# A change to a kernel

A Trainium2 kernel in raw Bass. Each change is traced through the code before it is run; then its result is given, and at the end why.

## The inputs

From the reference program:

~~~python
kernel_name = 'mk_vit_tower_postln_d2_tok_img768_r4_195dc9'
~~~

The reference program's inputs, by name, type and shape:

~~~text
x: float32 [8, 3, 128, 128]
L0_tok_w_patch: float32 [768, 192]
L0_tok_b_patch: float32 [192]
L0_tok_g1: float32 [192]
L0_tok_beta1: float32 [192]
L0_tok_w_qkv: float32 [192, 2304]
L0_tok_w_out: float32 [768, 192]
L0_tok_b_out: float32 [192]
L0_tok_g2: float32 [192]
L0_tok_beta2: float32 [192]
L0_tok_w_ff1: float32 [192, 768]
L0_tok_b_ff1: float32 [768]
L0_tok_w_ff2: float32 [768, 192]
L0_tok_b_ff2: float32 [192]
L0_attn_wq: float32 [4, 192, 192]
L0_attn_wk: float32 [4, 192, 192]
L0_attn_wv: float32 [4, 192, 192]
L0_attn_wo: float32 [4, 192, 192]
L0_attn_w_gate: float32 [192, 768]
L0_attn_w_up: float32 [192, 768]
L0_ffn_v_w: float32 [192]
L0_ffn_v_b: float32 []
L0_ffn_gate_w: float32 [192, 8]
L0_ffn_gate_b: float32 [8]
L0_ffn_w1: float32 [8, 192, 768]
L0_ffn_b1: float32 [8, 768]
L0_ffn_w2: float32 [8, 768, 192]
L0_ffn_b2: float32 [8, 192]
L0_ffn_out_w: float32 [2, 192]
L0_ffn_out_b: float32 [192]
L0_ffn_bk_scale: float32 [192]
L1_attn_log_slope: float32 [12]
L1_attn_Wq: float32 [192, 192]
L1_attn_Wk: float32 [192, 192]
L1_attn_Wv: float32 [192, 192]
L1_attn_Wo: float32 [192, 192]
L1_attn_Wg1: float32 [192, 16]
L1_attn_Wg2: float32 [16, 192]
L1_attn_ln_w: float32 [192]
L1_attn_ln_b: float32 [192]
L1_ffn_moe0_W1: float32 [192, 768]
L1_ffn_moe0_b1: float32 [768]
L1_ffn_moe0_W2: float32 [768, 192]
L1_ffn_moe0_b2: float32 [192]
L1_ffn_A1_W: float32 [5, 192, 768]
L1_ffn_A1_b: float32 [5, 768]
L1_ffn_A2_W: float32 [5, 768, 192]
L1_ffn_A2_b: float32 [5, 192]
L1_ffn_G_W: float32 [6, 192, 2]
L1_ffn_mids: int32 [64]
~~~

## The kernel

This version passes the check below. Parts that the changes do not touch are left out, as marked.

~~~python
from contextlib import ExitStack
import numpy as np
import concourse.bass as bass
from concourse import mybir
F32 = mybir.dt.float32
I32 = mybir.dt.int32
F32R = mybir.dt.float32r
ALU = mybir.AluOpType
ACT = mybir.ActivationFunctionType
AX = mybir.AxisListType
P = 128
B, C, IMG, PATCH = 8, 3, 128, 16
GRID = IMG // PATCH
S = GRID * GRID
T = B * S
NT = T // P
D = 192
DB = D - P
CH = ((0, P), (P, DB))
H = 12
PAIRS = H // 2
DH0 = 64
DH = D // H
MLP = 768
NF = MLP // P
EA = 4
EM = 8
NCLS = 6
NC = NCLS * B
EPS = 1e-5
NEG = -1e30
QK = ((0, 0, P, 0), (1, 0, P, P), (0, P, DB, 2 * P), (1, P, DB, 2 * P + DB))
R_FF1, R_MOE, R_M0, R_A1, R_LNA, R_LNB = 0, NF, NF * 9, NF * 10, NF * 15, NF * 15 + 4
NROWS = R_LNB + 4
WT_BANK = (2, 2, 0, 0)
TURN_OF = {1: 1, 2: 2, 3: 4, 4: 5, 5: 6}
def vit_tower(nc, a, out):
    ctx = ExitStack()
    with ctx:
        def sb(name, shape, dt=F32):
            return ctx.enter_context(nc.sbuf_tensor(name, shape, dt))
        def sem(name):
            return ctx.enter_context(nc.semaphore(name))
        def carve(region):
            at = [0]
            def take(*dims, rows=P):
                n = int(np.prod(dims))
                v = region[0:rows, at[0]:at[0] + n]
                at[0] += n
                assert at[0] <= region.shape[1], at[0]
                names = ["a", "b", "c", "d", "e"][:len(dims)]
                if len(dims) > 1:
                    v = v.rearrange(f"p ({' '.join(names)}) -> p {' '.join(names)}", **dict(zip(names, dims)))
                return v
            return take
        ps = ctx.enter_context(nc.psum_tensor("ps", [P, 8, 512], F32))
# ... lines 57 to 68 left out
        par_i = sb("par_i", [P, 1], I32)
        parity = sb("parity", [P, 2])
# ... lines 71 to 75 left out
        dist = sb("dist", [P, S])
# ... lines 77 to 120 left out
        NSLOT = 3
# ... lines 122 to 124 left out
        HALF = 2 * 12 * D
# ... lines 126 to 133 left out
            def __init__(self, v, n, tokens=False):
                self.high, self.low, self.both = (v[:, k * n:(k + 1) * n] for k in range(3))
                self.lowB = v[:, 3 * n:4 * n] if tokens else None
# ... lines 137 to 151 left out
        wg2 = take(D)
# ... lines 153 to 162 left out
        g1T = take(T)
# ... lines 164 to 233 left out
        def col(i):
            return colc[:, i:i + 1]
        def two(bank):
            return ps[:, bank:bank + 2, 0:2 * D]
        def two_t(bank, i):
            return ps[:, bank + i // 2, (i % 2) * D:(i % 2) * D + D]
        def pairs_of(x):
            return x.rearrange("p (a b) d -> p a (b d)", a=2)
        tok2, xn2 = pairs_of(tok[:, :, :]), pairs_of(xn[:, :, :])
        def heads_of(x, m, g):
            return x.rearrange("p (m g n) -> p m g n", m=m, g=2)[:, :, g]
        def patch_in(c, half):
            return ps[:, 2 * (c % 2) + half, :].rearrange("p (w hp ph b) -> p ph b hp w", w=4, ph=2, b=B)
        def patch_out(c, half):
            v = xpT[:, 2 * c:2 * c + 2, :].rearrange("p ph (b hp w) -> p ph b hp w", b=B, w=GRID)
            return v[:, :, :, :, 4 * half:4 * half + 4]
        def send(queue, b):
            r = S * (b % 2)
            for r0, r1 in ((2 * B, S), (NCLS, 2 * B)):
                queue.dma_start(out[b, r0:r1, :], xn[r + r0:r + r1, b // 2, :]).then_inc(s["out_done"], 16)
        block = ctx.enter_context(nc.Block())
        @block.sync
        def _(sp):
            def load(dst, src, name):
                sp.dma_start(dst, src).then_inc(s[name], 16)
# ... lines 259 to 302 left out
            load(bk3[0:3], a["bk"].partition_broadcast(3), "small_in")
            sp.wait_ge(s["consts_made"], 1)
            for x in range(5):
                g = 32 * (x % 4)
# ... lines 307 to 321 left out
            for e in range(EM):
# ... lines 323 to 330 left out
                if e == NSLOT - 1:
# ... lines 332 to 334 left out
                    for x in range(5):
                        for c, (r0, n) in enumerate(CH):
                            load(a1w[0:n, x, c], a["a1w"][x, r0:r0 + n], "a_in")
                        load(a2w[:, x], a["a2w"][x].rearrange("(f p) n -> p f n", p=P), "a_in")
                    sp.wait_ge(s["pad_made"], 4)
                    load(a1w[DB:DB + 1, :, 1, :], a["a1b"].rearrange("(o e) f -> o e f", o=1), "a_in")
            for b in range(B):
# ... lines 342 to 346 left out
        def _(pool):
            steps = [0]
            def link(ins):
                steps[0] += 1
                ins.then_inc(s["pool_step"], 1)
                pool.wait_ge(s["pool_step"], steps[0])
            told = {}
            def tell(ins, name):
                told[name] = told.get(name, 0) + 1
                ins.then_inc(s[name], 1)
                pool.wait_ge(s[name], told[name])
# ... lines 358 to 379 left out
            for v in (wqkv[DB:P, 1, 2 * H * DH0:], gw[DB:P, 1, :], vw[DB:P, 1, :], gwc[DB:P, 1, :, :],
                      wvo3[DB:P, 0, 1, :]):
                link(pool.memset(v, 0.0))
            tell(pool.memset(wvo3[DB:P, 1, 1, :], 0.0), "pad_made")
            link(pool.memset(sel, 0.0))
            link(pool.memset(selm, 0.0))
            link(pool.tensor_copy(sel[0:96, 0], ident[0:96, 0:96].rearrange("p (k n) -> p k n", k=3)))
            link(pool.tensor_copy(sel[96:P, 0, :, 0:B], ident[96:P, 96:96 + 3 * B].rearrange("p (k b) -> p k b", k=3)))
            for g in range(3):
# ... lines 389 to 391 left out
                if g < 2:
                    link(ins)
            tell(ins, "sel_made")
            lns = [0]
            def rsqrt(g, rows=P, n=2):
                lns[0] += 1
                i = slice(2 * g, 2 * g + n)
                pool.wait_ge(s["var_ready"], lns[0])
                link(pool.tensor_scalar(rstd[0:rows, i], mv[0:rows, i, 1], EPS, None, ALU.add))
                tell(pool.tensor_tensor(rstd[0:rows, i], rstd[0:rows, i], neghalf[0:rows, i], ALU.pow), "rstd_ready")
            def norm():
                rsqrt(0)
                rsqrt(1)
            def add_bias(name, n):
                pool.wait_ge(s["ln_done"], NT * n)
                if n == 1:
                    pool.wait_ge(s["bcast_in"], 6 * 16)
                for i in range(NT):
                    ins = pool.tensor_tensor(tok[:, i, :], tok[:, i, :], bc[name][:, :], ALU.add)
                tell(ins, "bias_added")
            norm()
            add_bias("b_out", 1)
            pool.wait_ge(s["raw_in"], 16 * 8)
            for c, (r0, n) in enumerate(CH):
                for e in range(EA):
                    ins = pool.tensor_copy(rawo[0:n, c, e].rearrange("p h (a d) -> p h a d", a=PAIRS),
                                           raw[0:n, c, e, 3, :].rearrange("p (a h d) -> p h a d", a=PAIRS, h=2))
            tell(ins, "rawo_done")
            pool.wait_ge(s["k0_mm"], PAIRS)
            link(pool.memset(wT[0][DB:P, 1, :], 0.0))
            tell(pool.memset(wT[1][DB:P, 1, :], 0.0), "pad_made")
            norm()
            add_bias("b_ff2", 2)
            pool.wait_ge(s["h_mm"], NF)
            link(pool.memset(wT[2][DB:P, 1, :], 0.0))
            tell(pool.memset(wT[3][DB:P, 1, :], 0.0), "pad_made")
            link(pool.memset(kbd, 0.0))
            link(pool.memset(kbdB, 0.0))
            link(pool.memset(qm[DB:P, 1], 0.0))
            link(pool.memset(vbd, 0.0))
            for k in range(2):
                for im in range(2):
                    r = slice(64 * im, 64 * im + 64)
                    ins = pool.memset(vbd[r, k, :, :, im, 2 * DH:2 * DH + 1], 1.0)
                    if (k, im) != (1, 1):
                        link(ins)
            tell(ins, "zeros_made")
            pool.wait_ge(s["decay_exp"], 1)
            for h in range(2):
                r = slice(64 * h, 64 * h + 64)
                ins = pool.affine_select(out=decay[r, 0:PAIRS], in_=decay[r, 0:PAIRS], compare_op=ALU.is_ge, fill=0.0, base=0,
                                         pattern=[[0, PAIRS], [1, S]], channel_multiplier=-1)
                if h == 0:
                    link(ins)
            tell(ins, "decay_done")
            norm()
            pool.wait_ge(s["chain_in"], 1)
            pool.dma_start(chA[0:8], vrow.rearrange("o (b n) -> o b n", n=S)).then_inc(s["rowmv_in"], 16)
            pool.dma_start(chA[8:16], vrev.rearrange("o (b n) -> o b n", n=S)).then_inc(s["rowmv_in"], 16)
            pool.wait_ge(s["gu_mm"], NT)
            pool.wait_ge(s["silu_done"], NT)
            pool.wait_ge(s["ln_done"], 3 * NT)
            tell(pool.memset(a1w[DB:P, :, 1, :], 0.0), "pad_made")
            pool.wait_ge(s["chain_in"], 2)
            pool.dma_start(chE, chS[8:16]).then_inc(s["chE_in"], 16)
            pool.wait_ge(s["feat_out"], 1)
            for k in range(2):
                pool.dma_start(frow[k:k + 1].rearrange("o (b n) -> o b n", n=S), chF[:, k, :]).then_inc(s["chF_in"], 16)
            pool.wait_ge(s["h_mm"], NF * EM)
            tell(pool.memset(vbd3, 0.0), "zeros_made")
            norm()
            pool.wait_ge(s["xT_mm"], 5)
            for i in range(NT):
                ins = pool.tensor_tensor(xn[:, i, :], xn[:, i, :], bc["ln_b"][:, :], ALU.add)
            tell(ins, "bias_added")
            norm()
            pool.wait_ge(s["y_half"], 2)
            tell(pool.memset(hcT, 0.0), "zeros_made")
            norm()
            rsqrt(0)
            rsqrt(0, 96, 1)
            rsqrt(1)
        @block.scalar
        def _(act):
            for c in range(C):
                act.wait_ge(s["xr_T"], 2 * c + 2)
                act.activation(patch_out(c, 1), patch_in(c, 1), ACT.Copy).then_inc(s["xpT_act"], 1)
            def weights_high(w, raw_w):
                act.activation(w.high, raw_w[:, 0, 0:w.high.shape[1]], ACT.Copy).then_inc(s["wx_hiA"], 1)
                act.activation(w.both, raw_w[:, 1, 0:w.high.shape[1]], ACT.Copy).then_inc(s["wx_hi"], 1)
            def heads_high(g):
                act.wait_ge(wqkv_in[g], 48)
                act.activation(heads_of(wqkx.high, 2, g), heads_of(wqkv[:, 0], 3, g)[:, 0:2],
                               ACT.Copy).then_inc(s["wx_hiA"], 1)
                act.activation(heads_of(wqkx.both, 2, g), heads_of(wqkv[:, 1], 3, g)[:, 0:2],
                               ACT.Copy).then_inc(s["wx_hi"], 1)
            def tokens_out(n, x, bank, norm=None):
                def out_of(dst, src, c):
                    if norm is None:
                        return act.activation(dst, src, ACT.Copy)
                    r = (R_LNA, R_LNB)[c] + norm
                    return act.activation(dst, src, ACT.Identity, bias=col(r + 1), scale=col(r))
                act.wait_ge(s["xT_mm"], n)
                out_of(xT[:, 0, :], ps[:, bank, :], 0).then_inc(s["xT_act"], 1)
                out_of(x.high, ps[:, bank, :], 0).then_inc(s["xs_hiA"], 1)
                act.wait_ge(s["xT_dve"], n)
                out_of(x.both, ps[:, bank + 1, :], 1).then_inc(s["xs_hi"], 1)
            heads_high(0)
            def turned_weights(e):
                act.wait_ge(s["wt_mm"], e + 1)
                at0 = WT_BANK[e]
                act.activation(wT[e][:, 0, 0:2 * D], ps[:, at0, 0:2 * D], ACT.Copy)
                act.activation(wT[e][:, 0, 2 * D:3 * D], ps[:, at0 + 1, 0:D], ACT.Copy)
                act.activation(wT[e][0:DB, 1, 2 * D:3 * D], ps[0:DB, at0 + 1, D:2 * D], ACT.Copy)
                act.activation(wguT[e][:, 0, :], ps[:, at0 + 4, 0:2 * D], ACT.Copy).then_inc(s["wt_act"], 1)
            act.wait_ge(s["colc_done"], 1)
            tokens_out(1, xs0, 6, norm=0)
            def exp0(hp):
                act.wait_ge(s["sub0"], hp + 1)
                act.activation(p0[:, hp % 2], p0[:, hp % 2], ACT.Exp, scale=DH0 ** -0.5).then_inc(s["exp0"], 1)
            def pT_out(hp):
                act.wait_ge(s["t0_mm"], hp + 1)
                if hp >= 2:
                    act.wait_ge(s["pv0_mm"], hp - 1)
                act.activation(pT0[:, hp % 2].rearrange("p a b -> p (a b)"), ps[:, 5, :],
                               ACT.Copy).then_inc(s["pT0_done"], 1)
            def q0_out(hp):
                act.wait_ge(s["q0_mm"], hp + 1)
                if hp >= 2:
                    act.wait_ge(s["s0_mm"], hp - 1)
                act.activation(qT0[:, hp % 2, :], ps[:, 0, :], ACT.Copy).then_inc(s["q0_done"], 1)
                act.wait_ge(s["k0_mm"], hp + 1)
                act.activation(kT0[:, hp % 2, :], ps[:, 1, :], ACT.Copy).then_inc(s["k0_done"], 1)
            def v0_out(hp):
                act.wait_ge(s["v0_mm"], hp + 1)
                if hp >= 2:
                    act.wait_ge(s["pv0_mm"], hp - 1)
                act.activation(v0[:, hp % 2].rearrange("p a b -> p (a b)"), ps[:, 2, :],
                               ACT.Copy).then_inc(s["v0_done"], 1)
# ... lines 531 to 547 left out
            jobs = [0]
            def hidden(dst, bias0, func, tiles=range(NF)):
                for f in tiles:
                    bank = jobs[0] % 4
                    jobs[0] += 1
                    act.wait_ge(s["h_mm"], jobs[0])
                    act.activation(dst[:, f, :], ps[:, bank, :], func, bias=col(bias0 + f)).then_inc(s["h_act"], 1)
            hidden(ffh, R_FF1, ACT.Gelu)
# ... lines 556 to 559 left out
            def k_out(e):
                for c, (r0, n) in enumerate(CH):
                    act.wait_ge(s["qk1_mm"], 3 * e + c + 2)
                    if c == 0 and e >= 1:
                        act.wait_ge(s["s1_mm"], NT * e)
                    for g in range(n // 32):
                        r = slice(32 * g, 32 * g + 32)
                        src = ps[DB + 32 * g:DB + 32 * g + 32, 5, :] if c else ps[r, 4, :]
                        ins = act.activation((kbdB if c else kbd)[r, :, g, :],
                                             src.rearrange("p (b j) -> p b j", b=B), ACT.Copy)
                    ins.then_inc(s["qk1_act"], 1)
            def v_out(e):
                for j in range(2):
                    act.wait_ge(s["v1_mm"], 2 * e + j + 1)
                    if j == 0 and e >= 2:
                        act.wait_ge(s["pv1_mm"], NT * (e - 1))
                    for im in range(2):
                        r = slice(64 * im, 64 * im + 64)
                        ins = act.activation(
                            vbd[r, e % 2, 2 * j:2 * j + 2, :, im, 0:2 * DH],
                            ps[r, 5 + j, 0:2 * D].rearrange("p (m a d) -> p m a d", m=2, a=PAIRS), ACT.Copy)
                    ins.then_inc(s["v1_done"], 1)
            def exp1(n):
                act.wait_ge(s["sub1"], n + 1)
                act.activation(p1[:, n % 2], p1[:, n % 2], ACT.Exp).then_inc(s["exp1"], 1)
            def pT1_out(n):
                act.wait_ge(s["t1_mm"], n + 1)
                if n >= 2:
                    act.wait_ge(s["pv1_mm"], n - 1)
                act.activation(pT1[:, n % 2].rearrange("p (a b) c -> p a (b c)", a=2), ps[:, 0:2, 0:3 * P],
                               ACT.Copy).then_inc(s["pT1_done"], 1)
            act.wait_ge(s["dist_ready"], 2)
            for p in range(PAIRS):
                ins = act.activation(decay[:, p, :], dist[:, :], ACT.Exp, scale=slope[:, p:p + 1])
            ins.then_inc(s["decay_exp"], 1)
            def w1_high(e):
                act.wait_ge(w1_in[e % NSLOT], 48 * (e // NSLOT + 1))
                if e >= 2:
                    act.wait_ge(s["h_mm"], NF * e)
                act.activation(w1x[e % 2].high, w1s[:, e % NSLOT, 0], ACT.Copy)
                act.activation(w1x[e % 2].both, w1s[:, e % NSLOT, 1], ACT.Copy).then_inc(s["w1_hi"], 1)
# ... lines 601 to 628 left out
            for e in range(EM):
                if e >= 2:
                    act.wait_ge(s["y_mm"], e - 1)
                hidden(hT[:, e % 2], R_MOE + NF * e, ACT.Gelu_apprx_tanh)
                if e + 2 < EM:
                    w1_high(e + 2)
# ... lines 635 to 652 left out
            def keys(c, n, bank):
                for h in range(2):
                    ins = act.activation(km3[0:n, c, :, h, :], ps[0:n, bank, :].rearrange("p (b j) -> p b j", b=B),
                                         ACT.Silu, scale=parity[0:n, h:h + 1])
                return ins
            act.wait_ge(s["gate1_mm"], 1)
# ... lines 659 to 672 left out
                act.wait_ge(s["hc_mm"], k + 1)
                act.activation(hc[:, k * T:(k + 1) * T], ps[:, 6 + k, :], ACT.Gelu).then_inc(s["hc_done"], 1)
            hidden(hT[:, 0], R_M0, ACT.Gelu)
            act.wait_ge(s["fin_ready"], 2)
            send(act, 2)
            send(act, 3)
            act.wait_ge(s["fin_ready"], 3)
            for k in range(3):
                act.dma_start(out[:, 2 * k:2 * k + 2, :].rearrange("b i d -> i b d"),
                              clsx[32 * k:32 * k + 2 * B, :]).then_inc(s["out_done"], 16)
            act.wait_ge(s["fin_ready"], 5)
            send(act, 6)
            send(act, 7)
        @block.vector
        def _(dve):
            steps = [0]
            def link(ins):
                steps[0] += 1
                ins.then_inc(s["dve_step"], 1)
                dve.wait_ge(s["dve_step"], steps[0])
            def pixels_in(c):
                dve.wait_ge(x_in[c], 16)
                dve.tensor_copy(xq[:, c].rearrange("p w (r q) -> p r w q", r=8),
                                xr[:, c, :].rearrange("p (r w q) -> p r w q", r=8, w=GRID)).then_inc(s["xq_done"], 1)
            dve.wait_ge(s["consts_made"], 1)
            link(dve.tensor_scalar(par_i[:, :], par_i[:, :], 4, 1, ALU.logical_shift_right, ALU.bitwise_and))
            link(dve.tensor_copy(parity[:, 1:2], par_i[:, :]))
            link(dve.tensor_scalar(parity[:, 0:1], parity[:, 1:2], -1.0, 1.0, ALU.mult, ALU.add))
            dve.tensor_scalar(dist[:, :], dist[:, :], 0.0, None, ALU.max).then_inc(s["dist_ready"], 1)
            for c in range(C):
                pixels_in(c)
                dve.wait_ge(s["xr_T"], 2 * c + 1)
                dve.tensor_copy(patch_out(c, 0), patch_in(c, 0)).then_inc(s["xpT_dve"], 1)
            def weights_low(w, raw_w, n):
                k = w.high.shape[1]
                dve.wait_ge(s["wx_hiA"], n)
                dve.tensor_tensor(w.low, raw_w[:, 0, 0:k], w.high.bitcast(F32), ALU.subtract)
                dve.wait_ge(s["wx_hi"], n)
                dve.tensor_tensor(w.both[DB:P], raw_w[DB:P, 1, 0:k], w.both[DB:P].bitcast(F32),
                                  ALU.subtract).then_inc(s["wx_lo"], 1)
            def tokens_low(x, n):
                dve.wait_ge(s["xs_hiA"], n)
                dve.wait_ge(s["xT_dve"], TURN_OF[n])
                dve.tensor_tensor(x.low, xT[:, 0, :], x.high.bitcast(F32), ALU.subtract)
                dve.wait_ge(s["xs_hi"], n)
                dve.tensor_tensor(x.lowB, xT[:, 1, :], x.both.bitcast(F32),
                                  ALU.subtract).then_inc(s["xs_lo"], 1)
            def heads_low(g):
                dve.wait_ge(s["wx_hiA"], g + 1)
                dve.tensor_tensor(heads_of(wqkx.low, 2, g), heads_of(wqkv[:, 0], 3, g)[:, 0:2],
                                  heads_of(wqkx.high.bitcast(F32), 2, g), ALU.subtract)
                dve.wait_ge(s["wx_hi"], g + 1)
                dve.tensor_tensor(heads_of(wqkx.both[DB:P], 2, g), heads_of(wqkv[DB:P, 1], 3, g)[:, 0:2],
                                  heads_of(wqkx.both[DB:P].bitcast(F32), 2, g), ALU.subtract).then_inc(s["wx_lo"], 1)
            lns = [0]
            def moments(src, g, rows=P, n=2):
                tiles = range(2 * g, 2 * g + n)
                for i in tiles:
                    ins = dve.bn_stats(bn[0:rows, i, :], src(i))
                link(ins)
                for i in tiles:
                    ins = dve.bn_aggr(mv[0:rows, i, :], bn[0:rows, i, :])
                ins.then_inc(s["var_ready"], 1)
            def deviation():
                lns[0] += 1
                dve.wait_ge(s["rstd_ready"], lns[0])
            def centre(src, dst, g, rows=P, n=2, done="ln_done"):
                deviation()
                for i in range(2 * g, 2 * g + n):
                    dve.tensor_scalar(dst(i), src(i), mv[0:rows, i, 0:1], rstd[0:rows, i:i + 1],
                                      ALU.subtract, ALU.mult).then_inc(s[done], 1)
            def of(x):
                return lambda i: x[:, i, :]
            dve.wait_ge(s["bpatch_in"], 16)
            for j in range(2):
                dve.wait_ge(s["patch_mm"], j + 1)
                ins = dve.tensor_tensor(tok[:, 2 * j:2 * j + 2, :], ps[:, 4 + 2 * j:6 + 2 * j, 0:D],
                                        bc["b_patch"][:, :].unsqueeze(1).to_broadcast([P, 2, D]), ALU.add)
                link(ins)
                moments(of(tok), j)
            centre(of(tok), of(xn), 0)
            dve.wait_ge(s["colc_mm"], 1)
            dve.tensor_copy(colc[:, 0:NROWS], ps[:, 1, 0:NROWS]).then_inc(s["colc_done"], 1)
            centre(of(tok), of(xn), 1)
            heads_low(0)
            def turned_weights(e):
                dve.wait_ge(s["wt_mm"], e + 1)
                at0 = WT_BANK[e]
                dve.tensor_copy(wT[e][0:DB, 1, 0:2 * D], ps[0:DB, at0 + 2, 0:2 * D])
                dve.tensor_copy(woT[e][0:96, :, :], ps[0:96, at0 + 3, 0:2 * D].rearrange("p (a b) -> p a b", a=2))
                r = slice(DB * (e % 2), DB * (e % 2) + DB)
                dve.tensor_copy(wguT[e - e % 2][r, 1, :], ps[r, at0 + 5, 0:2 * D]).then_inc(s["wt_dve"], 1)
            dve.wait_ge(s["xT_mm"], 1)
            dve.tensor_scalar(xT[:, 1, :], ps[:, 7, :], col(R_LNB), col(R_LNB + 1),
                              ALU.mult, ALU.add).then_inc(s["xT_dve"], 1)
            tokens_low(xs0, 1)
            def softmax0_in(hp):
                k = hp % 2
                dve.wait_ge(s["s0_mm"], hp + 1)
                if hp >= 2:
                    dve.wait_ge(s["t0_mm"], hp - 1)
                sc = ps[:, 3:5, 4 * S * k:4 * S * (k + 1)].rearrange("p h (b j) -> p h b j", b=4)
                mx = mx0[:, 0, :].rearrange("p (h b) -> p h b", h=2)
                link(dve.tensor_reduce(mx, sc, AX.X, ALU.max))
                dve.tensor_tensor(p0[:, k].rearrange("p (h b) j -> p h b j", h=2), sc,
                                  mx.unsqueeze(3).to_broadcast([P, 2, 4, S]), ALU.subtract).then_inc(s["sub0"], 1)
            def softmax0_out(hp):
                k = hp % 2
                dve.wait_ge(s["exp0"], hp + 1)
                link(dve.tensor_reduce(mx0[:, 1, :], p0[:, k], AX.X, ALU.add))
                link(dve.reciprocal(mx0[:, 1, :], mx0[:, 1, :]))
                dve.tensor_tensor(p0[:, k], p0[:, k], mx0[:, 1, :].unsqueeze(2).to_broadcast([P, B, S]),
                                  ALU.mult).then_inc(s["p0_done"], 1)
            def out0(hp):
                dve.wait_ge(s["pv0_mm"], hp + 1)
                dve.tensor_copy(oT0[:, hp, :].rearrange("p (t m i) -> p m t i", t=NT, m=2),
                                ps[:, 6:8, 0:NT * S].rearrange("p m (t i) -> p m t i", t=NT)).then_inc(s["oT0_done"], 1)
# ... lines 790 to 800 left out
            def residual(branch, g):
                toks[0] += 1
                dve.wait_ge(s["tok_mm"], toks[0])
                dve.tensor_tensor(tok[:, 2 * g:2 * g + 2, :], tok[:, 2 * g:2 * g + 2, :], branch,
                                  ALU.add).then_inc(s["tok_done"], 1)
                dve.wait_ge(s["tok_done"], toks[0])
            dve.wait_ge(s["bcast_in"], 6 * 16)
            for h in range(2):
                r = slice(64 * h, 64 * h + 64)
                ins = dve.tensor_copy(slope[r, :], slopes[r, :].rearrange("p (a h) -> p h a", h=2)[:, h])
            ins.then_inc(s["dist_ready"], 1)
            weights_low(wffx, wff1, 3)
            dve.wait_ge(s["bias_added"], 1)
# ... lines 814 to 820 left out
            dve.tensor_scalar(xT[:, 1, :], ps[:, 1, :], col(R_LNB + 2), col(R_LNB + 3),
                              ALU.mult, ALU.add).then_inc(s["xT_dve"], 1)
            tokens_low(xs0, 2)
            turned_weights(1)
            dve.wait_ge(s["bias_added"], 2)
            def two_tiles(bank):
                return ps[:, bank, 0:2 * D].rearrange("p (a b) -> p a b", a=2)
# ... lines 828 to 833 left out
            def q_out(e):
                for c, (r0, n) in enumerate(CH):
                    dve.wait_ge(s["qk1_mm"], 3 * e + 2 * c + 1)
                    if c == 0 and e >= 1:
                        dve.wait_ge(s["s1_mm"], NT * e)
                    for h in range(2):
                        ins = dve.tensor_scalar(qm[0:n, c, :, h, :],
                                                ps[0:n, 3 + 2 * c, :].rearrange("p (b i) -> p b i", b=B),
                                                parity[0:n, h:h + 1], None, ALU.mult)
                    ins.then_inc(s["qk1_dve"], 1)
# ... lines 844 to 871 left out
            def oT_out(q):
                dve.wait_ge(s["ot1_mm"], 2 * q + 2)
                if q % 2 == 0 and q >= 2:
                    dve.wait_ge(s["wo1_mm"], q)
                at = 256 * (q % 2)
                dve.tensor_copy(
                    oT1[0:96, :, at:at + 256].rearrange("p h (m i) -> p h m i", m=4),
                    ps[0:96, 2, :].rearrange("p (m h i) -> p h m i", m=4, h=2)).then_inc(s["ot1_done"], 1)
            dve.wait_ge(s["zeros_made"], 1)
            def w1_low(e):
                dve.wait_ge(s["w1_hi"], e + 1)
                w = w1x[e % 2]
                dve.tensor_tensor(w.low, w1s[:, e % NSLOT, 0], w.high.bitcast(F32), ALU.subtract)
                dve.tensor_tensor(w.both[DB:P], w1s[DB:P, e % NSLOT, 1], w.both[DB:P].bitcast(F32),
                                  ALU.subtract).then_inc(s["w1_lo"], 1)
# ... lines 887 to 911 left out
            def gated(g):
                for i in (2 * g, 2 * g + 1):
                    dve.wait_ge(s["silu_done"], i + 1)
                    ins = dve.tensor_tensor(gsb[:, i, :], gsb[:, i, :], ps[:, 3 + i, D:2 * D], ALU.mult)
                link(ins)
                link(dve.tensor_tensor(tok[:, 2 * g:2 * g + 2, :], tok[:, 2 * g:2 * g + 2, :],
                                       gsb[:, 2 * g:2 * g + 2, :], ALU.add))
# ... lines 919 to 957 left out
            dve.tensor_tensor(comb, comb, lmx.unsqueeze(2).to_broadcast([P, NT, EM]),
                              ALU.mult).then_inc(s["comb_done"], 1)
            dve.wait_ge(s["comb_done"], 1)
            link(dve.tensor_tensor(ow3[0:3], ow3[0:3], bk3[0:3], ALU.mult))
            dve.wait_ge(s["rowmv_in"], 32)
            dve.tensor_tensor(chB[:, :, 0], chA, alt, ALU.mult)
            link(dve.memset(chB[:, :, 1], -1.0))
            link(dve.tensor_copy(chS[:, 0, :], chB[:, 0, :]))
            def chain_step(n):
                link(dve.tensor_tensor_reduce(out=chr_[:, 0:2], in0=chS[:, n - 1, :], in1=chS[:, n - 1, :], scale=1.0,
                                              scalar=0.0, op0=ALU.mult, op1=ALU.add, accum_out=chr_[:, 2:3]))
                link(dve.reciprocal(chr_[:, 3:4], chr_[:, 2:3]))
                link(dve.scalar_tensor_tensor(chS[:, n, :], chS[:, n - 1, :], chr_[:, 3:4], chB[:, n, :],
                                              ALU.mult, ALU.add))
            def chains_end():
                dve.tensor_tensor(chS[:, :, 0], chS[:, :, 0], alt, ALU.mult).then_inc(s["chain_in"], 1)
            def features():
                dve.wait_ge(s["chE_in"], 16)
                dve.tensor_tensor(chG[:, 0, :], chS[0:8, :, 0], chE[:, ::-1, 0], ALU.add)
                link(dve.tensor_tensor(chG[:, 1, :], chS[0:8, :, 1], chE[:, ::-1, 1], ALU.add))
                dve.tensor_tensor(chG[:, 0, :], chG[:, 0, :], chA[0:8], ALU.subtract)
                link(dve.tensor_scalar(chG[:, 1, :], chG[:, 1, :], 1.0, None, ALU.add))
                link(dve.tensor_tensor(chQ, chG, chG, ALU.mult))
                link(dve.tensor_tensor(chQ[:, 0, :], chQ[:, 0, :], chQ[:, 1, :], ALU.add))
                link(dve.reciprocal(chQ[:, 1, :], chQ[:, 0, :]))
                dve.tensor_tensor(chF[:, 0, :], chG[:, 0, :], chQ[:, 1, :], ALU.mult)
                link(dve.scalar_tensor_tensor(chF[:, 1, :], chG[:, 1, :], -1.0, chQ[:, 1, :], ALU.mult, ALU.mult))
                dve.tensor_scalar(chF, chF, 10.0, -10.0, ALU.min, ALU.max).then_inc(s["feat_out"], 1)
            PER = 11
            FIRST = S - PER * (EM - 3)
            for n in range(1, FIRST):
                chain_step(n)
            def weighted(dst, e, i):
                return dve.scalar_tensor_tensor(dst[:, i, :], two_t(4 + 2 * (e % 2), i), comb[:, i, e:e + 1],
                                                xn[:, i, :], ALU.mult, ALU.add)
            for e in range(EM):
                if e == EM - 2:
# ... lines 995 to 1003 left out
                    ins = weighted(xn, e, i)
                ins.then_inc(s["y_done"], 1)
                dve.wait_ge(s["y_done"], e + 1)
                if e == 0:
                    dve.wait_ge(s["combT_mm"], 1)
                    dve.tensor_copy(combT[0:EM], ps[0:EM, 6, :]).then_inc(s["combT_done"], 1)
                for n in range(FIRST + PER * e, min(S, FIRST + PER * (e + 1))):
                    chain_step(n)
                if e == EM - 4:
                    chains_end()
                    w1_low(EM - 1)
                    features()
            weights_low(w3x, wqk3, 4)
            for g in range(2):
                dve.wait_ge(s["y_half"], g + 1)
                weighted(tok, EM - 1, 2 * g)
                link(weighted(tok, EM - 1, 2 * g + 1))
                moments(of(tok), g)
                centre(of(tok), of(xn), g)
            dve.wait_ge(s["xT_mm"], 5)
            dve.tensor_copy(xT[:, 1, :], ps[:, 1, :]).then_inc(s["xT_dve"], 1)
            tokens_low(xs, 4)
            weights_low(wm0x, m0w1, 5)
            dve.wait_ge(s["gate1_mm"], 1)
            dve.tensor_copy(g1T[DB:DB + 16], ps[DB:DB + 16, 3, :]).then_inc(s["gate1_done"], 1)
            dve.wait_ge(s["gate3_mm"], 1)
            dve.tensor_copy(gate3[:, 0, :], ps[:, 6, :])
            dve.tensor_copy(gate3[0:DB, 1, :], ps[0:DB, 7, :]).then_inc(s["gate3_out"], 1)
            dve.wait_ge(s["decay_done"], 1)
            fade = decay[:, :, :].rearrange("p (q r) i -> p q r i", q=2)
            def decayed(g, q, r):
                bank = 4 * g + (r.start if q == 0 else r)
                src = (ps[:, bank:bank + 2, 0:4 * S].rearrange("p r (b i) -> p r b i", b=4) if q == 0 else
                       ps[:, bank, :].rearrange("p (q b i) -> p q b i", q=2, b=4))
                return dve.tensor_tensor(E3[g][:, q, r], src, fade[:, q, r].unsqueeze(2).to_broadcast([P, 2, 4, S]),
                                         ALU.mult)
            for g in range(2):
                dve.wait_ge(s["e3_mm"], g + 1)
                decayed(g, slice(0, 2), 0)
                decayed(g, slice(0, 2), 1)
                ins = decayed(g, 0, slice(2, 4))
                ins.then_inc(s["e3_done"], 1)
            dve.wait_ge(s["gate3_done"], 1)
            for g in range(2):
                dve.wait_ge(s["pv3_mm"], g + 1)
                at = slice(4 * S * g, 4 * S * (g + 1))
                for c, (r0, n) in enumerate(CH):
                    ins = dve.tensor_tensor(xT[0:n, c, at], gate3[0:n, c, at], ps[0:n, 2 * g + c, 0:4 * S], ALU.mult)
                ins.then_inc(s["og_done"], 1)
            def branch(i):
                return two_t(4, i)
            def scaled(g):
                for i in (2 * g, 2 * g + 1):
                    ins = dve.scalar_tensor_tensor(tok[:, i, :], branch(i), mv[:, i, 0:1], bc["ln_w"][:, :],
                                                   ALU.subtract, ALU.mult)
                link(ins)
            def joined(g):
                deviation()
                for i in (2 * g, 2 * g + 1):
                    ins = dve.scalar_tensor_tensor(tok[:, i, :], tok[:, i, :], rstd[:, i:i + 1], xn[:, i, :],
                                                   ALU.mult, ALU.add)
                link(ins)
            for g in range(2):
# ... lines 1067 to 1081 left out
            def class_tokens(c, n):
                return xT[0:n, c, :].rearrange("p (b n) -> p n b", n=S)[:, 0:NCLS, :].rearrange(
                    "p (k r) b -> p k r b", r=2)
# ... lines 1085 to 1090 left out
            for c, (r0, n) in enumerate(CH):
                for q in range(2):
                    ins = dve.tensor_tensor(xg[:, c, q, :].rearrange("p (i b) -> p i b", i=NCLS),
                                            xT[:, c, :].rearrange("p (b n) -> p n b", n=S)[:, 0:NCLS, :],
                                            gwc[:, c, :, q:q + 1].to_broadcast([P, NCLS, B]), ALU.mult)
            ins.then_inc(s["xg_done"], 1)
            tokens_low(xs, 5)
# ... lines 1098 to 1110 left out
            def chosen(rows, k, q):
                return dve.tensor_tensor(selm[rows, k, :, 0:2 * B], sel[rows, k, :, 0:2 * B],
                                         cls_m[rows, q, :].rearrange("p (k n) -> p k n", k=3), ALU.mult)
# ... lines 1114 to 1135 left out
            def finish(g):
                dve.wait_ge(s["y_half"], 2 + g + 1)
                link(dve.tensor_tensor(tok2[:, g], tok2[:, g], ps[:, 4 + g, 0:2 * D], ALU.add))
                moments(of(tok), g)
                centre(of(tok), of(xn), g, done="fin_ready")
# ... lines 1141 to 1146 left out
        def _(pe):
            def mm(o, l, r, start, stop):
                return pe.matmul(o, l, r, start=start, stop=stop)
            def tr(o, i):
                k = i.shape[0]
                return pe.transpose(o, i, ident[0:k, 0:k])
            def keep_busy(n, bank):
                for _ in range(n):
                    pe.matmul(ps[:, bank, 0:P], ident[:, :], ident[:, :], start=True, stop=True)
            def turn_pixels(c):
                pe.wait_ge(s["xq_done"], c + 1)
                if c >= 2:
                    pe.wait_ge(s["xpT_dve"], c - 1)
                    pe.wait_ge(s["xpT_act"], c - 1)
                for half in range(2):
                    for w in range(4):
                        ins = tr(ps[:, 2 * (c % 2) + half, w * P:(w + 1) * P], xq[:, c, 4 * half + w, :])
                    ins.then_inc(s["xr_T"], 1)
            def patches(c, tiles):
                pe.wait_ge(s["xpT_dve"], c + 1)
                pe.wait_ge(s["xpT_act"], c + 1)
                for i in tiles:
                    for ph in range(2):
                        ins = mm(ps[:, 4 + i, 0:D], xpT[:, 2 * c + ph, i * P:(i + 1) * P], wpatch[:, ph, c, :],
                                 c == 0 and ph == 0, c == C - 1 and ph == 1)
                    if c == C - 1 and i % 2:
                        ins.then_inc(s["patch_mm"], 1)
# ... lines 1174 to 1187 left out
            def turn_weights(e):
# ... lines 1189 to 1210 left out
                ins.then_inc(s["wt_mm"], 1)
            def turn_tokens(x, n, normed=None, bank=6, twice=False, halves=None):
                for i in range(NT):
                    if halves:
                        pe.wait_ge(s[halves], i // 2 + 1)
                    if normed:
                        pe.wait_ge(s["ln_done"], NT * (normed - 1) + i + 1)
                    for c, (r0, rn) in enumerate(CH):
                        ins = tr(ps[0:rn, bank + c, i * P:(i + 1) * P], x[:, i, r0:r0 + rn])
                    if twice:
                        ins = mm(ps[DB:P, bank + 1, i * P:(i + 1) * P], x[:, i, P:D], ident[:, :], True, True)
                ins.then_inc(s["xT_mm"], 1)
            def xT_ready(n):
                pe.wait_ge(s["xT_act"], n)
                pe.wait_ge(s["xT_dve"], n)
# ... lines 1226 to 1228 left out
            def split_product(o, w, n, x, turn=0):
                if turn:
                    pe.wait_ge(s["xs_hi"], turn)
                mm(o, w.high[:, n], x.high, True, False)
                mm(o, w.low[:, n], x.high, False, False)
                mm(o, w.both[:, n], x.both, False, False)
                if turn:
                    pe.wait_ge(s["xs_lo"], turn)
                mm(o, w.high[:, n], x.low, False, False)
                return mm(o, w.both[:, n], x.lowB, False, True)
            def values_in0(hp):
                pe.wait_ge(wqkv_in[hp // 3], 48)
                if hp >= 1:
                    pe.wait_ge(s["v0_done"], hp)
                at = 2 * H * DH0 + hp * P
                for i in range(NT):
                    for c, (r0, n) in enumerate(CH):
                        ins = mm(ps[:, 2, i * P:(i + 1) * P], xT[:, c, i * P:(i + 1) * P], wqkv[:, c, at:at + P],
                                 c == 0, c == 1)
                ins.then_inc(s["v0_mm"], 1)
            def project0(hp):
                pe.wait_ge(s["wx_lo"], hp // 3 + 1)
                for m, (made, read) in enumerate((("q0_mm", "q0_done"), ("k0_mm", "k0_done"))):
                    if hp >= 1:
                        pe.wait_ge(s[read], hp)
                    at = m * H * DH0 + hp * P
                    split_product(ps[:, m, :], wqkx, slice(at, at + P), xs0,
                                  turn=int(hp == 0 and m == 0)).then_inc(s[made], 1)
# ... lines 1257 to 1270 left out
            def turn0(hp):
                k = hp % 2
                pe.wait_ge(s["p0_done"], hp + 1)
                if hp >= 1:
                    pe.wait_ge(s["pT0_done"], hp)
                for i in range(NT):
                    ins = tr(ps[:, 5, i * P:(i + 1) * P], p0[:, k, 2 * i:2 * i + 2, :].rearrange("p b j -> p (b j)"))
                ins.then_inc(s["t0_mm"], 1)
            def values0(hp):
# ... lines 1280 to 1291 left out
                ins.then_inc(s["pv0_mm"], 1)
            pe.wait_ge(s["pad_made"], 1)
            values_in0(0)
            project0(0)
            scores0(0)
            def joined0(k, i):
                return mm(ps[:, (i + 2) % NT, 0:D], oT0[:, k, i * P:(i + 1) * P], wout[:, k, :], k == 0, k == PAIRS - 1)
# ... lines 1299 to 1332 left out
            jobs = [0]
            def up(w, x, tiles=range(NF), turn=0):
                for f in tiles:
                    if jobs[0] >= 4:
                        pe.wait_ge(s["h_act"], jobs[0] - 3)
                    split_product(ps[:, jobs[0] % 4, :], w, slice(f * P, (f + 1) * P), x,
                                  turn if f == 0 else 0).then_inc(s["h_mm"], 1)
                    jobs[0] += 1
            def down(h, w, bank, halves=False, tiles=range(NT)):
                for i in tiles:
                    for f in range(NF):
                        ins = mm(two_t(bank, i), h[:, f, i * P:(i + 1) * P], w[:, f, :], f == 0, f == NF - 1)
                    if halves and i % 2:
                        ins.then_inc(s["y_half"], 1)
                if not halves:
                    ins.then_inc(s["y_mm"], 1)
# ... lines 1349 to 1367 left out
            pe.nop().then_inc(s["mixer_left"], 1)
            pe.wait_ge(s["pad_made"], 3)
            def project1(e):
                for x in range(3):
                    if x == 2 and e >= 1:
                        pe.wait_ge(s["s1_read"], NT * e)
                    for k, (k0, kn) in enumerate(CH):
                        ins = mm(ps[:, 3 + x, :], wT[e][:, k, x * P:(x + 1) * P], xT[:, k, :], k == 0, k == 1)
                    ins.then_inc(s["qk1_mm"], 1)
            def values_in(e):
                for j in range(2):
                    for m in range(2):
                        i = 2 * j + m
                        for k, (k0, kn) in enumerate(CH):
                            ins = mm(ps[:, 5 + j, m * D:m * D + D], xT[:, k, i * P:(i + 1) * P],
                                     wT[e][:, k, 2 * D:3 * D], k == 0, k == 1)
                    ins.then_inc(s["v1_mm"], 1)
# ... lines 1385 to 1400 left out
            def turn1(n):
                pe.wait_ge(s["exp1"], n + 1)
                if n >= 1:
                    pe.wait_ge(s["pT1_done"], n)
                for p in range(PAIRS):
                    ins = tr(ps[:, p // 3, (p % 3) * P:(p % 3 + 1) * P], p1[:, n % 2, p].rearrange("p m j -> p (m j)"))
                ins.then_inc(s["t1_mm"], 1)
            def values1(n):
                e, t = divmod(n, NT)
                pe.wait_ge(s["pT1_done"], n + 1)
                pe.wait_ge(s["v1_done"], 2 * e + 1 + t // 2)
                if n >= 1:
                    pe.wait_ge(s["o1_done"], n)
                w = 2 * (2 * DH + 1)
                for p in range(PAIRS):
                    ins = mm(ps[:, 7, p * w:(p + 1) * w], pT1[:, n % 2, p, :],
                             vbd[:, e % 2, t, p].rearrange("p m d -> p (m d)"), True, True)
                ins.then_inc(s["pv1_mm"], 1)
            def turn_o(n):
                pe.wait_ge(s["o1_done"], n + 1)
                if n % 2 == 0 and n >= 2:
                    pe.wait_ge(s["ot1_done"], n // 2)
                if n % NT == 0 and n >= NT:
                    pe.wait_ge(s["fT_dve"], n // NT)
                for m in range(2):
                    at = (2 * (n % 2) + m) * P
                    ins = tr(ps[0:96, 2, at:at + P], o1[:, n % 2, m].rearrange("p a d -> p (a d)"))
                ins.then_inc(s["ot1_mm"], 1)
            def join(e, c):
                if c == 0:
                    pe.wait_ge(s["ot1_done"], 2 * e + 2)
                else:
                    pe.wait_ge(s["fT_act"], e + 1)
                r0, n = CH[c]
                at = DB * (e % 2) if c else 0
                for h in range(2):
                    ins = mm(ps[at:at + n, 2, :], woT[e][0:96, h, r0:r0 + n], oT1[0:96, h, :], h == 0, h == 1)
                ins.then_inc(s["wo1_mm"], 1)
            pe.wait_ge(s["zeros_made"], 1)
            def gate_up(i, chunks):
                for e, c in chunks:
                    ins = mm(ps[:, 3 + i, 0:2 * D], fT[:, e, c, i * P:(i + 1) * P], wguT[e][:, c, :],
                             e == 0 and c == 0, e == EA - 2 and c == 1)
                return ins
# ... lines 1445 to 1489 left out
            keep_busy(14, 2)
            turn_tokens(xn, 4, 3, bank=0, twice=True)
            xT_ready(4)
            def gates():
                pe.wait_ge(s["small_in"], 16 * 17)
                for c in range(2):
                    ins = mm(ps[0:1, 4, :], vw[:, c, :], xT[:, c, :], c == 0, c == 1)
                ins.then_inc(s["v_mm"], 1)
                for i in range(NT):
                    for c in range(2):
                        ins = mm(ps[:, 5, i * EM:(i + 1) * EM], xT[:, c, i * P:(i + 1) * P], gw[:, c, :],
                                 c == 0, c == 1)
                ins.then_inc(s["lg_mm"], 1)
            for e in range(EM + 1):
                if e < EM:
                    pe.wait_ge(s["w1_lo"], e + 1)
                    if e == 0:
                        up(w1x[0], xs, range(2), turn=3)
                        gates()
                    up(w1x[e % 2], xs, range(2 if e == 0 else 0, NF))
                if e == 1:
                    pe.wait_ge(s["comb_done"], 1)
# ... lines 1512 to 1514 left out
                if e == EM - 1:
                    pe.wait_ge(s["chF_in"], 32)
                    pe.wait_ge(s["y_done"], EM - 2)
                    for i in range(NT):
                        mm(two_t(6, i), combT[0:EM, i * P:(i + 1) * P], b2m[0:EM], True, False)
                        ins = mm(two_t(6, i), frow[:, i * P:(i + 1) * P], ow3[0:3], False, True)
                    ins.then_inc(s["extra_mm"], 1)
                if e >= 1:
# ... lines 1523 to 1527 left out
                    if d >= 2:
                        pe.wait_ge(s["y_done"], d - 1)
                    pe.wait_ge(s["h_act"], NF * (d + 2))
                    pe.wait_ge(w2_in[d % NSLOT], 16 * (d // NSLOT + 1))
                    down(hT[:, d % 2], w2s[:, d % NSLOT], 4 + 2 * (d % 2), halves=d == EM - 1)
            keep_busy(10, 2)
            turn_tokens(xn, 5, 4, bank=0, twice=True)
            xT_ready(5)
            pe.wait_ge(s["s3_in"], 16 * 20)
            for b in range(B):
                for c in range(2):
                    wv = wvo3[:, 0, c, :].rearrange("p (a h d) -> p h a d", a=PAIRS, h=2)
                    for h in range(2):
                        at = b % 4 * PAIRS * DH
                        ins = mm(ps[64 * h:64 * h + 64, 4 + b // 4, at:at + PAIRS * DH],
                                 xT[:, c, b * S:(b + 1) * S], wv[:, h], c == 0, c == 1)
                if b % 4 == 3:
                    ins.then_inc(s["v3_mm"], 1)
            pe.wait_ge(s["wx_lo"], 4)
            split_product(ps[0:DB + 16, 3, :], w3x, slice(2 * P + DB, 2 * D + 16), xs, 4).then_inc(s["gate1_mm"], 1)
            split_product(ps[:, 0, :], w3x, slice(0, P), xs).then_inc(s["q3_mm"], 1)
            split_product(ps[:, 1, :], w3x, slice(P, 2 * P), xs).then_inc(s["q3_mm"], 1)
            split_product(ps[0:DB, 2, :], w3x, slice(2 * P, 2 * P + DB), xs).then_inc(s["q3_mm"], 1)
            pe.wait_ge(s["gate1_done"], 1)
            for c, (r0, n) in enumerate(CH):
                ins = mm(ps[0:n, 6 + c, :], wg2[DB:DB + 16, r0:r0 + n], g1T[DB:DB + 16], True, True)
            ins.then_inc(s["gate3_mm"], 1)
            pe.wait_ge(s["q3_done"], 4)
            for g in range(2):
                if g == 1:
                    pe.wait_ge(s["v3_done"], 2)
                    pe.wait_ge(s["gate3_out"], 1)
                for b in range(4):
                    for p in range(PAIRS):
                        q, r = divmod(p, 4)
                        k = slice(32 * r, 32 * r + 32)
                        at = (4 * q + b) * S
                        ins = mm(ps[:, 4 * g + r, at:at + S], km3[k, q, 4 * g + b].rearrange("p h j -> p (h j)"),
                                 q3[k, q, (4 * g + b) * S:(4 * g + b + 1) * S], True, True)
                ins.then_inc(s["e3_mm"], 1)
            pe.wait_ge(s["v3_done"], 2)
            for g in range(2):
                pe.wait_ge(s["e3_done"], g + 1)
                for b in range(4):
                    for p in range(PAIRS):
                        q, r = divmod(p, 4)
                        ins = mm(ps[32 * r:32 * r + 32, 2 * g + q, b * S:(b + 1) * S],
                                 vbd3[:, 4 * g + b, p].rearrange("p h d -> p (h d)"), E3[g][:, q, r, b], True, True)
                ins.then_inc(s["pv3_mm"], 1)
            for i in range(NT):
# ... lines 1578 to 1582 left out
            keep_busy(25, 2)
            turn_tokens(xn, 6, 5, bank=0, twice=True)
            xT_ready(6)
            pe.wait_ge(s["xc_done"], 1)
            pe.wait_ge(s["a_in"], 16 * 16)
            pe.wait_ge(s["pad_made"], 4)
            def class_hidden(cols, k, at, tiles):
                for c in range(2):
                    for g, x, f in tiles:
                        ins = mm(ps[32 * g:32 * g + 32, 6 + k, at:at + cols], xc[:, c, x, :],
                                 a1w[:, x, c, f * P:f * P + cols], c == 0, c == 1)
                return ins
# ... lines 1595 to 1603 left out
            pe.wait_ge(s["hc_done"], 2)
            for f in range(NF):
                tr(ps[:, 6 + f // 4, f % 4 * P:(f % 4 + 1) * P], hc[:, f * P:(f + 1) * P])
            for j in range(2):
                ins = tr(ps[:, 7, 2 * P + 96 * j:2 * P + 96 * j + 96], hc[0:96, (NF + j) * P:(NF + j + 1) * P])
            ins.then_inc(s["hct_mm"], 1)
            up(wm0x, xs, range(5, NF))
            pe.wait_ge(s["h_act"], jobs[0] - 1)
            pe.wait_ge(s["hct_done"], 1)
            for f in range(NF):
                for x in range(4):
                    mm(ps[32 * x:32 * x + 32, 2, 0:D], hcT[:, f, x, :], a2w[:, x, f, :], f == 0, f == NF - 1)
            for j in range(2):
                for g in range(3):
# ... lines 1618 to 1634 left out
_INS = {
# ... lines 1636 to 1647 left out
def kernel(**inputs):
# ... lines 1649 to 1654 left out
    for short, name in _INS.items():
# ... lines 1656 to 1659 left out
        args[short] = nc.dram_tensor(f"in_{short}", v.shape, _mybir.dt.from_np(v.dtype), kind="ExternalInput").ap()
    out = nc.dram_tensor("out_0", (8, 64, 192), _mybir.dt.float32, kind="ExternalOutput").ap()
# ... lines 1662 to 1665 left out
~~~

## The check

Each version is built for the chip and then run in the instruction-level simulator with its race detector on. The run must end, and the outputs must be finite and agree with the reference within bounds. A version can fail by a data race, a semaphore race, a deadlock, NaN or inf, wrong values, a read of memory that it has not written, or a refusal by the build. The simulator fills memory that was never written with NaN and refuses most reads of bytes that still belong to an earlier tile.

## Change 1, to the kernel above

~~~diff
--- before.py
+++ after.py
@@ -451,6 +451,7 @@
             pool.wait_ge(s["gu_mm"], NT)
             pool.wait_ge(s["silu_done"], NT)
             pool.wait_ge(s["ln_done"], 3 * NT)
+            link(pool.memset(wg2[0:DB], 0.0))
             tell(pool.memset(a1w[DB:P, :, 1, :], 0.0), "pad_made")
             pool.wait_ge(s["chain_in"], 2)
             pool.dma_start(chE, chS[8:16]).then_inc(s["chE_in"], 16)
@@ -694,11 +695,6 @@
                 dve.wait_ge(x_in[c], 16)
                 dve.tensor_copy(xq[:, c].rearrange("p w (r q) -> p r w q", r=8),
                                 xr[:, c, :].rearrange("p (r w q) -> p r w q", r=8, w=GRID)).then_inc(s["xq_done"], 1)
-            dve.wait_ge(s["consts_made"], 1)
-            link(dve.tensor_scalar(par_i[:, :], par_i[:, :], 4, 1, ALU.logical_shift_right, ALU.bitwise_and))
-            link(dve.tensor_copy(parity[:, 1:2], par_i[:, :]))
-            link(dve.tensor_scalar(parity[:, 0:1], parity[:, 1:2], -1.0, 1.0, ALU.mult, ALU.add))
-            dve.tensor_scalar(dist[:, :], dist[:, :], 0.0, None, ALU.max).then_inc(s["dist_ready"], 1)
             for c in range(C):
                 pixels_in(c)
                 dve.wait_ge(s["xr_T"], 2 * c + 1)
@@ -743,6 +739,11 @@
                                       ALU.subtract, ALU.mult).then_inc(s[done], 1)
             def of(x):
                 return lambda i: x[:, i, :]
+            dve.wait_ge(s["consts_made"], 1)
+            link(dve.tensor_scalar(par_i[:, :], par_i[:, :], 4, 1, ALU.logical_shift_right, ALU.bitwise_and))
+            link(dve.tensor_copy(parity[:, 1:2], par_i[:, :]))
+            link(dve.tensor_scalar(parity[:, 0:1], parity[:, 1:2], -1.0, 1.0, ALU.mult, ALU.add))
+            dve.tensor_scalar(dist[:, :], dist[:, :], 0.0, None, ALU.max).then_inc(s["dist_ready"], 1)
             dve.wait_ge(s["bpatch_in"], 16)
             for j in range(2):
                 dve.wait_ge(s["patch_mm"], j + 1)
@@ -1025,7 +1026,7 @@
             tokens_low(xs, 4)
             weights_low(wm0x, m0w1, 5)
             dve.wait_ge(s["gate1_mm"], 1)
-            dve.tensor_copy(g1T[DB:DB + 16], ps[DB:DB + 16, 3, :]).then_inc(s["gate1_done"], 1)
+            dve.tensor_copy(g1T[0:DB + 16], ps[0:DB + 16, 3, :]).then_inc(s["gate1_done"], 1)
             dve.wait_ge(s["gate3_mm"], 1)
             dve.tensor_copy(gate3[:, 0, :], ps[:, 6, :])
             dve.tensor_copy(gate3[0:DB, 1, :], ps[0:DB, 7, :]).then_inc(s["gate3_out"], 1)
@@ -1549,8 +1550,9 @@
             split_product(ps[:, 1, :], w3x, slice(P, 2 * P), xs).then_inc(s["q3_mm"], 1)
             split_product(ps[0:DB, 2, :], w3x, slice(2 * P, 2 * P + DB), xs).then_inc(s["q3_mm"], 1)
             pe.wait_ge(s["gate1_done"], 1)
+            pe.wait_ge(s["pad_made"], 4)
             for c, (r0, n) in enumerate(CH):
-                ins = mm(ps[0:n, 6 + c, :], wg2[DB:DB + 16, r0:r0 + n], g1T[DB:DB + 16], True, True)
+                ins = mm(ps[0:n, 6 + c, :], wg2[0:DB + 16, r0:r0 + n], g1T[0:DB + 16], True, True)
             ins.then_inc(s["gate3_mm"], 1)
             pe.wait_ge(s["q3_done"], 4)
             for g in range(2):
~~~

### Trace

1. Hunks in order.
   - Pool: adds `link(pool.memset(wg2[0:DB], 0.0))` (64 rows, 192 columns) before the fourth `pad_made` tell.
   - Vector: the `consts_made` wait, three parity instructions and the `dist` clamp leave the top of the queue.
   - Vector: the same five lines return after `of`, before the `bpatch_in` wait.
   - Vector: the `g1T` copy widens from rows 64..79 to 0..79, source PSUM bank 3.
   - Tensor: adds `pe.wait_ge(s["pad_made"], 4)`; the `gate3` products widen from K=16 at partition 64 to K=80 at partition 0.

2. Can the moved block strand anyone? The pixel copies read `xr` and write `xq`, not parity or `dist`. The first `dve_step` users remain these links, and `link` counts in program order, so the values stay 1, 2, 3. ACT waits for `dist_ready` 2 before the decay exponentials; the second increment follows the `slope` copies, later in the Vector queue than the new place. Readers of `parity` are `q_out` on Vector, later in its queue, and `keys` on ACT, much later. `parity[:, 0:1]` is completed by a link before `dist_ready` rises. ACT needs nothing from the block during the pixel phase in the printed lines. It closes.

3. Can `pad_made` 4 be met, and by the right increments? Tells in Pool order are `wvo3` (1), `wT[1]` (2), `wT[3]` (3), `a1w` (4). All come from one queue, each followed by Pool's own wait. The waits directly before the fourth are `gu_mm` 4, `silu_done` 4 and `ln_done` 12, all from the second block, before the experts; ahead of them Pool waits for `chain_in` 1, which follows PE's `v_mm` in expert 0. PE asks for it after turn 5. There is no cycle. The `wg2` memset is linked before the fourth tell, so PE sees the zeros complete.

4. Do the numbers stay right? The stationary operand is `wg2[0:80, r0:r0+n]`, the moving one `g1T[0:80]`: K=80, start partition 0 on both, outputs of 128 and 64 rows in banks 6 and 7. That is legal. Rows 0..63 of the stationary operand are zero. Rows 0..63 of `g1T` come from `ps[0:80, 3, :]`, which `split_product(ps[0:DB + 16, 3, :], w3x, slice(2 * P + DB, 2 * D + 16), xs, 4)` writes: 400-320=80 columns, so 80 rows, all written. Zero times finite adds nothing. No NaN and no wrong value arises here.

5. Are the bytes of `wg2[0:64]` and `g1T[0:64]` free? Both are carved views, and the region assignments are left out. The load of `wg2` rows 64..79 is disjoint from the memset by partition. Earlier tenants of the lower rows are not visible, so this stays an open risk, with no finding.

6. What is in bank 3, rows 0..63, and who else reads it? By `QK`, `(1, P, DB, 2 * P + DB)` puts the second chunk of the keys at columns 320..383, so rows 0..63 of bank 3 are keys and rows 64..79 the gate. ACT defines `keys(c, n, bank)`, which reads `ps[0:n, bank, :]`, and directly after it waits `act.wait_ge(s["gate1_mm"], 1)`. The calls are left out, but the only product finished by `gate1_mm` is bank 3, so the call that follows is evidently the c=1 one with n=64, bank 3, twice (h=0 and 1). Vector also waits only `gate1_mm` 1, then copies.

7. Did the old copy meet that read? It touched rows 64..79, quadrant 2; `keys` touches rows 0..63, quadrants 0 and 1. The Trainium skill's PSUM page says different quadrants of one bank may be accessed together, while two engines on one bank and quadrant collide, reads against reads included. The new copy reads quadrants 0, 1 and 2. Both engines are released by the same increment, and no printed line orders one after the other. `gate1_done` is printed as waited on by PE alone, and before the change ACT had no cause to wait for it.

8. Could read against read be harmless to the check? The kernel elsewhere orders exactly such pairs: in `tokens_out`, `act.wait_ge(s["xT_dve"], n)` holds ACT's read of bank+1 until Vector's read of the same bank is done, though neither writes it. In `q_out` and `k_out`, bank 5 is split at row 64. `turned_weights` gives the two engines separate banks. The design treats same-quadrant reads as conflicts, and the check counts a PSUM bank conflict as a data race.

9. Does the widened read affect a later bank-3 write? `e3_mm` for g=0 reaches bank 3 after `gate1_done` and `q3_done` 4, so Vector's copy is finished. That closes.

10. Ranking: the unordered Vector and ACT reads of bank 3, quadrants 0 and 1, come first, since one increment releases both. Reuse of the carved bytes under the widened rows is a lesser, unseen risk, and would also be a race. Values and semaphore counts hold. The forecast is a data race by PSUM bank conflict. The remaining doubt is the left-out ACT lines after `gate1_mm`.

Verdict before the run: it fails with a data race (chance of passing: 20 in 100).

### Result

The version failed with a data race.

~~~text
PsumBankConflict: PSUM bank conflict (core 0): Activation READ(ps) and the earlier DVE READ(ps) both use PSUM bank 3, partitions 0-31, and nothing orders them: the earlier instruction is DVE instruction #629 and engine Activation is only synchronized with DVE instructions through #626.
Prior Instruction I-2031 : DVE TensorCopy wait:S[gate1_mm]>=1 out=[dt.float32@turned_set+1536:[[9216, 80], [1, 512]]] in=[dt.float32@ps_set+1536:[[4096, 80], [1, 512]]]  update:S[gate1_done]++1
Current Instruction I-909 : ACT Activation wait:S[gate1_mm]>=1 out=[dt.float32@turned_set+6912:[[9216, 64], [128, 8], [1, 64]]] in=[dt.float32@ps_set+1536:[[4096, 64], [1, 512]], 0, dt.float32@parity_set:[[2, 64], [1, 1]], 0] func=ActivationFunctionType.Silu 
~~~

## Trying a fix

Steps 6 to 8 found it: I-2031 (Vector, #629, 80 partitions) and I-909 (ACT, 64) read bank 3 after one `gate1_mm` increment; partitions 0-31 are reported. ACT, synchronized only through #626, must also wait for `gate1_done`, which keeps the wide copy.

~~~diff
--- before.py
+++ after.py
@@ -658,4 +658,5 @@
                 return ins
             act.wait_ge(s["gate1_mm"], 1)
+            act.wait_ge(s["gate1_done"], 1)
             keys(1, DB, 3).then_inc(s["q3_done"], 1)
             act.wait_ge(s["q3_mm"], 1)
~~~

Vector's copy alone raises `gate1_done`, so both `keys` reads follow it. A cycle would need `weights_low(wm0x, m0w1, 5)` to await later ACT work; but the copy ran before I-909, so ACT had likely raised `wx_hi` to 5 already. The copy's write of `g1T` also drew no report. What remains is a later conflict over carved bytes or in left-out ACT lines, a small risk. Chance of passing: 88 in 100.

The patched version passed the check.

The run confirms that with ACT also waiting for `gate1_done` the check finds no fault; nothing was run on a chip. The wide copy and the Pool memset stay, and the added wait puts both `keys` reads after the copy's read, so the patch cures the fault. It gives up the overlap of ACT's `keys` reads with that copy, and with the Vector work queued before it. The forecast's point on `wx_hi` rested on left-out ACT calls; the run ended without a deadlock. Narrowing Vector's copy would be another place, if something else zeroed `g1T[0:DB]`.

## Why change 1 failed

The deciding rule is in the Trainium skill's PSUM page: two engines may not read one bank and quadrant at once. Before the change the copy read only `ps[DB:DB + 16, 3, :]`, quadrant 2, which the `keys` reads do not touch, so quadrants alone kept the two engines apart and no wait was needed. A chip would be harmed whenever the reads overlap: the page measures `PSUM_COLLISION` for ScalarE-read with VectorE-read, with mostly wrong data. This kernel on a chip: not run.

The trace in hindsight. The forecast was right. Step 6, with the shared rows and the single release, and step 7, with the quadrant rule, decided it and hold. Step 6 inferred the left-out call of `keys`; the message bears it out with 64 input partitions of bank 3 and the `parity` scale. Step 5 left open whether the lower rows of `wg2` and `g1T` were free. The patched version keeps both the Pool memset and Vector's write of `g1T[0:DB]` and passes, so that doubt is settled for the check.

To carry over. When a PSUM copy is widened in partitions, list the 32-partition quadrants it newly enters and every access of another engine to that bank there, read or write, that no wait orders against the copy. Reads against reads need an order too.
